# A change to a kernel

A Trainium2 kernel in raw Bass. Each change is traced through the code before it is run; then its result is given, and at the end why.

## The kernel

This version passes the check below. Parts that the changes do not touch are left out, as marked.

~~~python
from contextlib import ExitStack
import concourse.bass as bass
from concourse import mybir
F32 = mybir.dt.float32
BF16 = mybir.dt.bfloat16
U8 = mybir.dt.uint8
ALU = mybir.AluOpType
ACT = mybir.ActivationFunctionType
P = 128
EPS = 1e-5
DT_MIN, DT_MAX = 0.001, 0.1
def mamba_and_binary_mlp_block(nc: bass.Bass, x, norm_w, ffn_w, in_w, conv_w, conv_b, dt_w, dt_b, b_w, c_w,
                               a_log, out_w, gate_w, up_w, down_w, k0, k1, k2, s0, s1, s2, out):
    B, T, D = x.shape
    E = in_w.shape[1] // 2
# ... lines 16 to 18 left out
    EH = E // P
# ... lines 20 to 22 left out
    Q = B // 2
    TAPS = conv_w.shape[0]
    XB = B // 2
# ... lines 26 to 28 left out
    TC = 16
    NC = T // TC
    HALF = B // 2
# ... lines 32 to 40 left out
    STEPS = 2 * TC
# ... lines 42 to 49 left out
    TG = STEPS
    NG = T // TG
    BODIES = T // STEPS
    GT = TG // TC
    GTOK = GT * P
    u_stage = nc.dram_tensor("u_stage", (HQ, HQ, 2, NS, T, E), BF16, kind="Internal").ap()
    dt_stage = nc.dram_tensor("dt_stage", (2, T // TS, Q, TS, E), F32, kind="Internal").ap()
    xn_stage = nc.dram_tensor("xn_stage", (B, T, D), F32, kind="Internal").ap()
    b_stage = nc.dram_tensor("b_stage", (NP, HQ, HQ, 2, NS, T, 2 * N), BF16, kind="Internal").ap()
    with ExitStack() as ctx:
        def sb(name, shape, dt=F32):
            return ctx.enter_context(nc.sbuf_tensor(name, shape, dt))
        def sem(name):
            return ctx.enter_context(nc.semaphore(name))
        ps = ctx.enter_context(nc.psum_tensor("ps", [P, 8, 512], F32))
        ident = sb("ident", [P, P])
        zero_b = sb("zero_b", [P, E], BF16)
        mhalf = sb("mhalf", [P, NJ])
        w_out = sb("w_out", [P, EH, D])
        w_gate = sb("w_gate", [P, I])
        w_up = sb("w_up", [P, I])
        w_down = sb("w_down", [P, IH, D])
        nw_col = sb("nw_col", [P, 1])
        fw_col = sb("fw_col", [P, 1])
        cb_col = sb("cb_col", [P, EH])
# ... lines 75 to 81 stand in the diff
        moving = sb("moving", [P, 2, TC, E], BF16)
        k0_raw = sb("k0_raw", [P, 2, H1], U8)
        k1_raw = sb("k1_raw", [P, H1 // P, H2], U8)
        k2_raw = sb("k2_raw", [P, H2 // P, D], U8)
        wait_mark = sb("wait_mark", [P, 1])
        table_mark = sb("table_mark", [P, 1])
        inv_d = sb("inv_d", [P, NJ])
        eps_t = sb("eps_t", [P, NJ])
        parity = sb("parity", [P, 2])
        first_weights = sem("first_weights")
        weights = sem("weights")
        bin_loaded = sem("bin_loaded")
        chunk_loaded = [sem("chunk_loaded0"), sem("chunk_loaded1")]
        b_loaded = [sem("b_loaded0"), sem("b_loaded1")]
        rows_zeroed = sem("rows_zeroed")
        blank_zeroed = sem("blank_zeroed")
        c_zeroed = sem("c_zeroed")
        c_masked = sem("c_masked")
        blank_stored = sem("blank_stored")
        const_set = sem("const_set")
        const_zero = sem("const_zero")
        const_done = sem("const_done")
        taps_ready = sem("taps_ready")
        x_loaded = [sem(f"x_loaded{k}") for k in range(B // 2)]
# ... lines 106 to 115 left out
        w_dt = c1.enter_context(nc.sbuf_tensor("w_dt", [P, EH, E], F32))
        cb_raw = c1.enter_context(nc.sbuf_tensor("cb_raw", [P, EH, 2, N], F32))
        w_cb = c1.enter_context(nc.sbuf_tensor("w_cb", [P, EH, 2, P], F32))
# ... lines 119 to 124 left out
        xc_feat = c1.enter_context(nc.sbuf_tensor("xc_feat", [P, 2, EH, T], F32))
# ... lines 126 to 135 left out
        n_feat = c1.enter_context(nc.sbuf_tensor("n_feat", [P, B, TPAD], F32))
# ... lines 137 to 141 left out
        ] + [(cb_col[:, h:h + 1], conv_b[h * P:(h + 1) * P].unsqueeze(1)) for h in range(EH)]
# ... lines 143 to 164 left out
        def load_u(sp, t, cb, hq):
            sp.dma_start(moving[window_rows(hq), cb].rearrange("r t e -> r (t e)"),
                         u_stage[hq, :, :, :, bass.ds(t, TC), :].rearrange("f b s t e -> (f b s) (t e)")
                         .unsqueeze(1).broadcast_to([BLOCKS, 2, TC * E])
                         ).then_inc(chunk_loaded[cb], 16)
        def load_b(sp, t, cb, hq):
            sp.dma_start(b_rows[window_rows(hq), cb, hq].rearrange("r t n -> r (t n)"),
                         b_stage[0:2, hq, :, :, :, bass.ds(t, TC), :].rearrange("r f b s t n -> (f b s) r (t n)")
                         ).then_inc(b_loaded[cb], 16)
        def load_outer(sp, t, cb, hq):
            for f in range(2):
                sp.dma_start(moving[outer_rows(hq, f), cb].rearrange("r t e -> r (t e)"),
                             u_stage[hq, f, :, 0:NP:2, bass.ds(t, TC), :].rearrange("b s t e -> (b s) (t e)")
                             ).then_inc(chunk_loaded[cb], 16)
                sp.dma_start(b_rows[outer_rows(hq, f), cb, hq].rearrange("r t n -> r (t n)"),
                             b_stage[2, hq, f, :, 0:NP:2, bass.ds(t, TC), :].rearrange("b s t n -> (b s) (t n)")
# ... lines 181 to 197 left out
        def batches(eng, slot, fillings={}):
            def run(q, bb):
                def at(stage, d):
                    sq, sbb = q + (bb + d) // 2, (bb + d) % 2
                    if not isinstance(q, int) or 0 <= sq * 2 + sbb < B:
                        stage(sq, sbb)
                slot(at)
            for s in range(-1, B + 2):
# ... lines 206 to 208 left out
        def after(eng, name, n, per=1, back=0):
            if isinstance(n, int) and n - back < 0:
                return
            eng.wait_ge((G if name in G else S)[name], (n - back + 1) * per)
        NRM, BT, XC, DTT, CB, XCT = 0, 1, 2, 4, 6, 6
        ZB = (XC, NRM, DTT)
# ... lines 215 to 227 left out
        x_in = pb("x_in", [P, GT, D])
        y_tok = pb("y_tok", [P, GT, E])
        f_nrm = pb("f_nrm", [P, 2, GT])
        square = pb("square", [P, GT, D])
        sumsq = pb("sumsq", [P, GT])
        xn = pb("xn", [P, GT, D])
        xn_feat = pb("xn_feat", [P, GTOK])
        gated = pb("gated", [P, EH, GTOK])
        x1 = pb("x1", [P, GT, D])
        base = pb("base", [P, GT, D])
        n2 = pb("n2", [P, GT, D])
# ... lines 239 to 242 left out
        result = pb("result", [P, GT, D])
        names = ("f_x_loaded f_xn_loaded f_xn_t_ready f_xn_feat_ready "
# ... lines 245 to 247 left out
                 "f_result f_stored f_rrms_sum")
        G = {n: sem(n) for n in names.split()}
# ... lines 250 to 257 left out
        def finish_groups(finish, i, k):
# ... lines 259 to 261 left out
                finish(i - 1, k)
            if not (isinstance(i, int) and i >= NG):
                finish(i, k - STEPS)
        def finish_last(finish):
            for k in range(STEPS):
                finish_groups(finish, BODIES, k)
            for k in range(STEPS, K_RESULT + 1):
                finish(NG - 1, k)
        def columns(ap, part, steps):
            n = ap.shape[-1] // len(steps)
            return ap[:, part * n:(part + 1) * n]
        def share(items, part, parts):
            return items[part * len(items) // parts:(part + 1) * len(items) // parts]
        start_zeroed = sem("start_zeroed")
        dt_loaded = [sem(f"dt_loaded{j}") for j in range(NDEC)]
        decay_ready = sem("decay_ready")
        self_decayed = [sem(f"self_decayed{p}") for p in range(Q // 2)]
        acc_decayed = sem("acc_decayed")
        self_input = sem("self_input")
        acc_state = sem("acc_state")
        self_state = [sem(f"self_state{p}") for p in range(Q // 2)]
        acc_copied = sem("acc_copied")
        contracted = sem("contracted")
# ... lines 285 to 290 stand in the diff
                for k in range(STEPS):
                    body(i, k, i % CYCLE, i // CYCLE)
        def acc_bank(m, k):
            return ACCP + (m * STEPS + k) % NACC
        def dec_slot(m, k):
            return (m * BTS + k // TS) % NDEC
        def dec_loads(m, r, k):
            return r * (CYCLE * BTS // NDEC) + (m * BTS + k // TS) // NDEC + 1
        def known(t):
            return isinstance(t, int)
        def wait_step(eng, s, t):
            if known(t) and t < 0:
                return
            eng.wait_ge(s, t + 1)
        with nc.Block() as block:
            @block.sync
            def _(sp):
                sp.dma_start(x_rows[:, 0:2], tokens_in[:, 0:2]).then_inc(x_loaded[0], 16)
                for dst, src in first_loads:
                    sp.dma_start(dst, src, allow_slow_non_contiguous=True).then_inc(first_weights, 16)
                for dst, src in loads:
                    sp.dma_start(dst, src, allow_slow_non_contiguous=True).then_inc(weights, 16)
                sp.dma_start(x_rows[:, 2:XB], tokens_in[:, 2:XB]).then_inc(x_loaded[1], 16)
                for dst, src in ((k0_raw, k0), (k1_raw, k1), (k2_raw, k2)):
                    sp.dma_start(dst[:], src.rearrange("(h p) f -> p h f", p=P)).then_inc(bin_loaded, 16)
                def load_dt(c, slot, waits):
                    wait_all(sp, waits)
                    for bb in range(2):
                        sp.dma_start(decay[bb:P:2, slot].rearrange("n q t e -> n (q t e)"),
                                     dt_stage[bb, bass.ds(c, 1)].rearrange("c q t e -> c (q t e)")
                                     .broadcast_to([N, Q * TS * E])
                                     ).then_inc(dt_loaded[slot], 16)
                def store_xn(n):
                    wait_all(sp, [(S["xnorm_ready"], n + 1)])
                    sp.dma_start(xn_stage[n:n + 1].rearrange("o (p j) d -> p o (j d)", j=NJ),
                                 xnorm[:].rearrange("p j d -> p (j d)").unsqueeze(1)).then_inc(S["xn_stored"], 16)
                def store(q, bb):
# ... lines 328 to 332 left out
                    if n + 2 < B:
# ... lines 334 to 350 left out
                for q in range(Q):
                    for bb in range(2):
                        n = q * 2 + bb
                        if n < B - XB and n % 2 == 0:
# ... lines 355 to 358 left out
                        if n == 0:
                            sp.wait_ge(blank_zeroed, 1)
                            sp.dma_start(b_stage[1, :, :, :, NP].rearrange("a f b (p j) n -> p (a f b) (j n)", j=NJ),
                                         moving[:, 1].rearrange("p t e -> p (t e)").rearrange("p (k n) -> p k n", k=B)
                                         ).then_inc(blank_stored, 16)
                        store(q, bb)
                sp.wait_ge(S["u_ready"], B)
                sp.wait_ge(S["xc_t_ready"], B)
                for bb in range(2):
                    sp.wait_ge(S[f"dt_stored{bb}"], Q * 16)
                for c in range(EARLY):
                    load_dt(c, c, [])
                chunk_stored(sp)
                for hq in range(HQ):
                    load_u(sp, 0, 0, hq)
                    load_b(sp, 0, 0, hq)
                load_outer(sp, 0, 0, 0)
                for c in range(EARLY, NDEC):
                    load_dt(c, c, [])
                for hq in range(HQ):
                    load_chunk(sp, TC, 1, hq)
                sp.wait_ge(S["z_ready"], B)
                sp.wait_ge(S["xn_stored"], 16 * B)
# ... lines 382 to 398 stand in the diff
                        for k in done:
                            if not (last and k // TS + NDEC - 1 >= BTS):
                                load_dt(i * BTS + k // TS + NDEC - 1, (m * BTS + k // TS - 1) % NDEC,
                                        [(self_state[1], t0 + k)])
                    first = known(i) and i == 0
                    if not first:
                        wait_all(sp, [(acc_state, t0 + 1)])
                        load_chunk(sp, t0 + TC, 1, 0)
                    next_dt(*range(TS, 5, TS))
                    if not first:
                        load_chunk(sp, t0 + TC, 1, 1)
                    next_dt(*([6] if TS == 2 else []))
                    if not (known(i) and i < 2):
                        store(i - 2)
                    next_dt(*range(8, 13, TS))
                    load_tokens(i)
                    next_dt(*range(12 + TS, 17, TS))
                    if not last:
                        wait_all(sp, [(acc_state, t0 + TC + 1)])
                        load_chunk(sp, t0 + STEPS, 0, 0)
                    next_dt(*range(16 + TS, 21, TS))
                    if not last:
                        load_chunk(sp, t0 + STEPS, 0, 1)
                    next_dt(*range(20 + TS, STEPS + 1, TS))
                for i in range(BODIES):
                    body(i, i % CYCLE, i == BODIES - 1)
                store(NG - 2)
                store(NG - 1)
                sp.wait_ge(G["f_stored"], 16 * GT * NG)
            @block.gpsimd
            def _(pool):
                nc.gpsimd.memset(ident[:], 0.0).then_inc(const_zero, 1)
                nc.gpsimd.memset(mhalf[:], -0.5)
                nc.gpsimd.memset(inv_d[:], 1.0 / D)
                nc.gpsimd.memset(eps_t[:], EPS).then_inc(const_set, 1)
                pool.wait_ge(const_zero, 1)
                nc.gpsimd.affine_select(out=ident[:], in_=ident[:], compare_op=ALU.not_equal, fill=1.0, base=0,
                                        pattern=[[-1, P]], channel_multiplier=1).then_inc(const_done, 1)
                nc.gpsimd.memset(zero_b[:], 0.0)
                nc.gpsimd.memset(n_feat[:, :, 0:PAD_L], 0.0)
                nc.gpsimd.memset(n_feat[:, :, PAD_L + T:TPAD], 0.0).then_inc(S["pads_ready"], 1)
                pool.wait_ge(const_set, 1)
                def norms(q, bb):
                    n = q * 2 + bb
                    after(pool, "moments_ready", n)
                    after(pool, "xnorm_ready", n, back=1)
                    var = mean_var[:, bb, :, 1]
                    steps = [
                        lambda: nc.gpsimd.tensor_tensor(nrm[:, 0], var, eps_t[:], ALU.add),
                        lambda: nc.gpsimd.tensor_tensor(nrm[:, 1], nrm[:, 0], mhalf[:], ALU.pow),
                        lambda: nc.gpsimd.tensor_tensor(nrm[:, 2], var, nrm[:, 1], ALU.mult),
                        lambda: nc.gpsimd.tensor_tensor(nrm[:, 3], nrm[:, 2], nrm[:, 1], ALU.mult),
                        lambda: nc.gpsimd.tensor_tensor(nrm[:, 3], nrm[:, 3], eps_t[:], ALU.add),
                        lambda: nc.gpsimd.tensor_tensor(nrm[:, 4], nrm[:, 3], mhalf[:], ALU.pow),
                    ]
# ... lines 454 to 456 left out
                    nc.gpsimd.tensor_tensor(nrm[:, 5], nrm[:, 4], nrm[:, 1], ALU.mult).then_inc(S["rms_ready"], 1)
                def first_rest(q, bb):
                    n = q * 2 + bb
                    if n == B - 1:
                        return
                    after(pool, "u_hi_ready", n)
                    after(pool, "u_split", n, back=1)
                    nc.gpsimd.tensor_tensor(u_rest[:], u_tok[:], u_parts[:, bb, 0], ALU.subtract
                                            ).then_inc(S["u_r1_ready"], 1)
                def second_rest(q, bb):
                    n = q * 2 + bb
                    if n >= B - 2:
# ... lines 469 to 482 left out
                    m.then_inc(S["cb_placed"], 1)
                batches(pool, slot, {0: prepare_scan})
                pool.wait_ge(S["b_split"], B)
                nc.gpsimd.memset(c_cols[:], 0.0).then_inc(c_zeroed, 1)
                def decay_self(i, k, m):
                    t = i * STEPS + k
                    if k % 2 == 0:
                        pool.wait_ge(decay_ready, i * (STEPS // 2) + k // 2 + 1)
                    if known(t) and t == 0:
                        pool.wait_ge(start_zeroed, 1)
                    for p in range(HQ):
                        wait_step(pool, self_state[p], t - 1)
                        nc.gpsimd.tensor_tensor(decayed[:, p], decay[:, dec_slot(m, k), p, k % TS, :],
                                                state[:, (k - 1) % RING, p * E:(p + 1) * E], ALU.mult
                                                ).then_inc(self_decayed[p], 1)
                def finish(g, k):
                    if k == K_RRMS_SUM:
                        after(pool, "f_sumsq_ready", g)
                        after(pool, "f_n2_ready", g, back=1)
                        nc.gpsimd.tensor_scalar(f_nrm[:, 0], sumsq[:], 1.0 / D, EPS, ALU.mult, ALU.add
                                                ).then_inc(G["f_rrms_sum"], 1)
                    if k == K_RRMS:
                        after(pool, "f_rrms_sum", g)
# ... lines 506 to 512 stand in the diff
                def step(i, k, m, r):
                    decay_self(i, k, m)
                    finish_groups(finish, i, k)
                chunks(pool, step)
                finish_last(finish)
            @block.tensor
            def _(pe):
                pe.wait_ge(const_done, 1)
                def transpose_normed(q, bb):
                    n = q * 2 + bb
                    after(pe, "normed_ready", n)
                    after(pe, "n_feat_ready", n, back=1)
                    for j in range(NJ):
                        m = nc.tensor.transpose(ps[:, NRM, j * P:(j + 1) * P], normed[:, bb, j], ident[:])
                    m.then_inc(S["normed_t_ready"], 1)
                def project(q, bb):
                    n = q * 2 + bb
                    if isinstance(n, int) and n == 0:
                        pe.wait_ge(taps_ready, 1)
                    after(pe, "n_feat_ready", n)
                    after(pe, "xc_ready", n, back=1)
                    for h in range(EH):
                        for k in range(TAPS):
                            m = nc.tensor.matmul(ps[:, XC + h, :], w_tap[:, k, h * P:(h + 1) * P],
                                                 n_feat[:, bass.ds(n, 1), k:k + T].rearrange("d o t -> d (o t)"),
                                                 start=(k == 0), stop=(k == TAPS - 1))
                        m.then_inc(S["xc_proj_ready"], 1)
                def project_z(n):
                    if n == 0:
                        pe.wait_ge(S["xc_ready"], B)
                    if n == 1:
                        pe.wait_ge(S["b_copied"], B)
                    if n == 2:
                        pe.wait_ge(S["v_ready"], B)
                    if n >= 3:
                        pe.wait_ge(S["z_ready"], n - 2)
                    for h in range(EH):
                        m = nc.tensor.matmul(ps[:, ZB[n % 3] + h, :], w_in[:, E + h * P:E + (h + 1) * P],
                                             n_feat[:, n, PAD_L:PAD_L + T], start=True, stop=True)
                    m.then_inc(S["z_proj_ready"], 1)
                def dt_products(q, bb):
# ... lines 554 to 557 left out
                    after(pe, "v_ready", n, back=1)
                    for j in range(NJ):
                        for h in range(EH):
                            m = nc.tensor.matmul(ps[:, DTT + j // 2, (j % 2) * E:(j % 2 + 1) * E],
                                                 xc_feat[:, bb, h, j:T:NJ], w_dt[:, h, :],
                                                 start=(h == 0), stop=(h == EH - 1))
                    m.then_inc(S["tok_proj_ready"], 1)
                def bc_products(q, bb):
                    n = q * 2 + bb
                    after(pe, "u_ready", n, back=1)
                    if isinstance(n, int) and n == 0:
                        pe.wait_ge(S["cb_placed"], 1)
                    for h in range(EH):
                        m = nc.tensor.matmul(ps[:, CB, :], w_cb[:, h, bb, :], xc_feat[:, bb, h, :],
                                             start=(h == 0), stop=(h == EH - 1))
                    m.then_inc(S["c_proj_ready"], 1)
                    def transpose_xc(tokens):
                        for j in tokens:
                            for h in range(EH):
# ... lines 577 to 581 left out
                    after(pe, "b_copied", n, back=1)
                    after(pe, "c_ready", n)
                    for j in range(NJ):
                        m = nc.tensor.transpose(
                            ps[:, BT, j * P:(j + 1) * P],
                            cb_feat[:, bb, bass.ds(q, 1), j:T:NJ].rearrange("n o t -> n (o t)"), ident[:])
# ... lines 588 to 596 left out
                for n in range(B):
                    project_z(n)
                for name in ("z_ready", "u_ready", "v_ready", "c_ready"):
                    pe.wait_ge(S[name], B)
                pe.wait_ge(S["b_copied"], B)
# ... lines 602 to 608 left out
                def acc_matmul(m, k, p):
                    cb, kk = (k // TC) % 2, k % TC
# ... lines 611 to 613 left out
                def self_matmul(k, p):
                    cb, kk = (k // TC) % 2, k % TC
                    return nc.tensor.matmul(ps[:, SELFP + k % 2, p * E:(p + 1) * E], b_rows[rows(0), cb, p, kk, :],
                                            moving[rows(0), cb, kk, :], start=True, stop=True)
                def wait_chunk(i, k):
                    cb, kk = (k // TC) % 2, k % TC
# ... lines 620 to 642 left out
                def contract(i, k):
                    t = i * STEPS + k
                    if known(t) and t < 0:
                        return
                    cb, kk = (k // TC) % 2, k % TC
                    if kk == 0:
                        chunk = i * 2 + k // TC
                        pe.wait_ge(c_placed, chunk + 1)
                        if not (known(chunk) and chunk < 1):
                            pe.wait_ge(y_kept, chunk)
                    wait_step(pe, self_state[1], t)
                    wait_step(pe, acc_copied, t)
                    for q in range(Q):
                        m = nc.tensor.matmul(ps[q * 32:(q + 1) * 32, YP, 0:E],
                                             c_cols[:, cb, q, kk * 2 * TC:(kk + 1) * 2 * TC],
                                             state[:, k % RING, q * E:(q + 1) * E],
                                             start=(kk == 0), stop=(kk == TC - 1))
                    m.then_inc(contracted, 1)
                def step(i, k, m, r):
                    if known(i) and i == 0 and k == 0:
                        self_first()
                    products(i, k, m)
                    contract(i, k - LAG)
# ... lines 666 to 672 stand in the diff
                        m.then_inc(G["f_xn_t_ready"], 1)
                    if k == K_Y_T:
                        pe.wait_ge(y_kept, (g + 1) * GT)
# ... lines 676 to 682 stand in the diff
                    if 0 <= j < GT:
                        if j == 0:
                            after(pe, "f_gated_ready", g)
                        for h in range(EH):
                            m = nc.tensor.matmul(ps[:, FA, j * P:(j + 1) * P], gated[:, h, j * P:(j + 1) * P],
                                                 w_out[:, h, :], start=(h == 0), stop=(h == EH - 1))
                        if j == GT - 1:
                            m.then_inc(G["f_proj_ready"], 1)
                    for r in range(2):
                        c = k - K_H1[r]
                        if 0 <= c < 2:
                            if c == 0 and r == 0 and known(g) and g == 0:
                                pe.wait_ge(bin_ready, 3)
                            if c == 0 and r == 0:
                                after(pe, "f_xn_feat_ready", g)
                                after(pe, "f_result", g, back=1)
                            elif c == 0:
                                pe.wait_ge(G["f_h1_ready"], g * 2 + r)
                            f = (2 * r + c) * P
                            m = nc.tensor.matmul(ps[:, FB, c * GTOK:(c + 1) * GTOK], w0[:, f:f + P], xn_feat[:],
                                                 start=True, stop=True)
                            if c == 1:
                                m.then_inc(G["f_h1_proj"], 1)
                    if k == K_N2_T:
                        after(pe, "f_n2_ready", g)
                        for j in range(GT):
                            m = nc.tensor.transpose(ps[:, FA, j * P:(j + 1) * P], n2[:, j], ident[:])
                        m.then_inc(G["f_n2_t_ready"], 1)
                    h = k - K_GATE
                    if 0 <= h < IH:
                        if h == 0:
                            after(pe, "f_n2_feat_ready", g)
                        m = nc.tensor.matmul(ps[:, FA, h * GTOK:(h + 1) * GTOK], w_gate[:, h * P:(h + 1) * P],
                                             n2_feat[:], start=True, stop=True)
                        if h == IH - 1:
                            m.then_inc(G["f_gate_ready"], 1)
                    if k in K_UP:
# ... lines 720 to 722 left out
                        m = nc.tensor.matmul(ps[:, FA, h * GTOK:(h + 1) * GTOK], w_up[:, h * P:(h + 1) * P],
                                             n2_feat[:], start=True, stop=True)
                        if h == IH - 1:
                            m.then_inc(G["f_up_ready"], 1)
                    for r in range(2):
                        part = k - K_H2[r]
                        if 0 <= part < H2_STEPS:
                            if part == 0 and r == 0:
                                after(pe, "f_h1_ready", g, per=2)
                            elif part == 0:
                                pe.wait_ge(G["f_h2_ready"], g * 2 + r)
# ... lines 734 to 737 left out
                            if part == H2_STEPS - 1:
                                m.then_inc(G["f_h2_proj"], 1)
                    part = k - K_LAST
                    if 0 <= part < LAST_STEPS:
                        if part == 0:
                            after(pe, "f_h2_ready", g, per=2)
# ... lines 744 to 747 left out
                        for j, c in share([(j, c) for j in range(GT) for c in range(len(terms))], part, LAST_STEPS):
                            m = nc.tensor.matmul(ps[:, FB, j * P:(j + 1) * P], terms[c][0][:, j * P:(j + 1) * P],
                                                 terms[c][1], start=(c == 0), stop=(c == len(terms) - 1))
                        if part == LAST_STEPS - 1:
                            m.then_inc(G["f_sum_ready"], 1)
                chunks(pe, step)
                for k in range(LAG):
                    contract(BODIES - 1, STEPS - LAG + k)
                finish_last(finish)
            @block.scalar
            def _(act):
                act.wait_ge(const_set, 1)
                nc.scalar.activation(table_mark[:], eps_t[:, 0:1], ACT.Silu)
                act.wait_ge(first_weights, NFIRST)
                act.wait_ge(S["pads_ready"], 1)
                def normed_to_sbuf(q, bb):
                    n = q * 2 + bb
                    after(act, "normed_t_ready", n)
                    nc.scalar.activation(
                        n_feat[:, bass.ds(n, 1), PAD_L:PAD_L + T].rearrange("d o (p j) -> d (o p) j", j=NJ),
                        ps[:, NRM, :].rearrange("d (j p) -> d p j", j=NJ), ACT.Copy, scale=nw_col[:, 0:1]
                    ).then_inc(S["n_feat_ready"], 1)
                def silus(q, bb):
                    n = q * 2 + bb
                    after(act, "xc_t_ready", n, back=2)
                    for h in range(EH):
                        act.wait_ge(S["xc_proj_ready"], n * EH + h + 1)
                        m = nc.scalar.activation(xc_feat[:, bb, h, :], ps[:, XC + h, :], ACT.Silu,
                                                 bias=cb_col[:, h:h + 1])
# ... lines 777 to 784 stand in the diff
                    after(act, "c_proj_ready", n)
                    nc.scalar.copy(cb_feat[:, bb, bass.ds(q, 1), :].rearrange("p o t -> p (o t)"),
                                   ps[:, CB, :]).then_inc(S["c_ready"], 1)
                def dt_exp(q, bb):
                    n = q * 2 + bb
                    after(act, "v_ready", n)
                    nc.scalar.activation(soft[:, 0], soft[:, 0], ACT.Exp).then_inc(S["exp_ready"], 1)
                    if n == 1:
                        act.wait_ge(weights, NWEIGHTS)
                        nc.scalar.activation(a_col[:, 1:2], a_col[:, 0:1], ACT.Exp).then_inc(a_exp, 1)
                        act.wait_ge(a_exp, 1)
                        nc.scalar.mul(a_col[:, 2:3], a_col[:, 1:2], -1.0).then_inc(a_ready, 1)
                def dt_log(q, bb):
                    n = q * 2 + bb
                    after(act, "p_ready", n)
                    nc.scalar.activation(soft[:, 0], soft[:, 1], ACT.Ln, bias=1.0).then_inc(S["ln_ready"], 1)
                    if isinstance(n, int) and n == B - 1:
                        for z in range(2):
                            silu_of_z(z)
                def first_parts(q, bb):
                    n = q * 2 + bb
                    if isinstance(n, int) and n == 0:
                        act.wait_ge(S["b_zeroed"], 1)
# ... lines 808 to 815 left out
                def second_parts(q, bb):
                    n = q * 2 + bb
                    if isinstance(n, int) and n == B - 1:
# ... lines 819 to 830 left out
                def place_c(chunk, cb):
                    grid = c_cols[:, cb]
                    places = bass.AP(grid.tensor, grid.offset,
                                     [grid.ap[0], [TC, 2], [TC * 2 * TC, Q], [2 * TC + 1, TC]])
                    nc.scalar.copy(places, cb_feat[:, :, :, chunk * TC:(chunk + 1) * TC]).then_inc(c_placed, 1)
                batches(act, slot)
                for z in range(3, B):
# ... lines 838 to 857 left out
                def step(i, k, m, r):
# ... lines 859 to 869 left out
                    chunk = i * 2 + k // TC
                    if k % TC == LAG + 8 and not (known(i) and i == 0 and k < TC or known(chunk) and chunk == NC - 1):
                        place_c(chunk + 1, (k // TC + 1) % 2)
                    finish_groups(finish, i, k)
                def finish(g, k):
                    if k == K_N2:
                        after(act, "f_rrms_ready", g)
                        after(act, "f_n2_t_ready", g, back=1)
                        for j in range(GT):
                            m = nc.scalar.activation(n2[:, j], x1[:, j], ACT.Copy, scale=f_nrm[:, 1, j:j + 1])
                        m.then_inc(G["f_n2_ready"], 1)
                    if k == K_SQUARE:
                        after(act, "f_x1_ready", g)
                        after(act, "f_rrms_ready", g, back=1)
                        for j in range(GT):
                            m = nc.scalar.activation(square[:, j], x1[:, j], ACT.Square, accum_out=sumsq[:, j:j + 1])
                        m.then_inc(G["f_sumsq_ready"], 1)
                    for r in range(2):
                        if k == K_H2_RELU[r]:
                            act.wait_ge(G["f_h2_proj"], g * 2 + r + 1)
                            nc.scalar.activation(h2[:, 2 * r:2 * r + 2, :].rearrange("p c t -> p (c t)"), ps[:, FB, :],
                                                 ACT.Relu, scale=s_fold[:, 0:1]).then_inc(G["f_h2_ready"], 1)
                    if k == K_GATE_TANH:
                        after(act, "f_gate_ready", g)
                        after(act, "f_sum_ready", g, back=1)
                        nc.scalar.activation(gate[:].rearrange("p h t -> p (h t)"), ps[:, FA, :], ACT.Tanh,
                                             scale=0.5).then_inc(G["f_gate_tanh_ready"], 1)
# ... lines 897 to 903 left out
            def _(dve):
                def moments(q, bb):
# ... lines 906 to 915 left out
                    if isinstance(n, int) and n == 0:
                        dve.wait_ge(first_weights, NFIRST)
                        for k in range(TAPS):
                            tap = nc.vector.tensor_tensor(w_tap[:, k, :], w_in[:, 0:E], conv_bc[:, k, :], ALU.mult)
# ... lines 920 to 922 left out
                def normalize(q, bb):
                    n = q * 2 + bb
                    after(dve, "rms_ready", n)
                    after(dve, "normed_t_ready", n, back=2)
                    for j in range(NJ):
                        m = nc.vector.tensor_scalar(normed[:, bb, j], token_tile(n, j), mean_var[:, bb, j, 0:1],
                                                    nrm[:, 5, j:j + 1], ALU.subtract, ALU.mult)
                    m.then_inc(S["normed_ready"], 1)
                def xn_tokens(q, bb):
                    n = q * 2 + bb
                    after(dve, "xn_stored", n, per=16, back=1)
                    for j in range(NJ):
                        m = nc.vector.tensor_scalar(xnorm[:, j], token_tile(n, j), mean_var[:, bb, j, 0:1],
                                                    nrm[:, 1, j:j + 1], ALU.subtract, ALU.mult)
                    m.then_inc(S["xnorm_ready"], 1)
                def dt_bias(q, bb):
# ... lines 939 to 942 left out
                    after(dve, "dt0_ready", n, back=1)
# ... lines 944 to 947 left out
                def b_to_sbuf(q, bb):
                    n = q * 2 + bb
                    after(dve, "b_proj_ready", n)
                    after(dve, "b_r1_ready", n, back=1)
                    nc.vector.tensor_copy(b_tok[:], ps[:, BT, :].rearrange("p (j n) -> p j n", j=NJ)[:, :, 1 - bb:P:2]
                                          ).then_inc(S["b_copied"], 1)
                def exp_to_p(q, bb):
                    n = q * 2 + bb
                    after(dve, "exp_ready", n)
                    after(dve, "log_err_ready", n, back=1)
# ... lines 958 to 964 left out
                def dt_and_u(q, bb):
# ... lines 966 to 977 left out
                    after(dve, "u_r1_ready", n, back=1)
                    nc.vector.tensor_tensor(u_tok[:].rearrange("p j e -> p (j e)"),
                                            ps[:, XCT:XCT + 2, :].rearrange("p a c -> p (a c)"),
                                            dt_tok[:, bb].rearrange("p j e -> p (j e)"), ALU.mult
                                            ).then_inc(S["u_ready"], 1)
                def first_rests(q, bb):
                    n = q * 2 + bb
                    if n == B - 1:
# ... lines 986 to 989 left out
                        after(dve, "u_split", n, back=1)
# ... lines 991 to 993 left out
                    after(dve, "b_split", n, back=1)
                    nc.vector.tensor_tensor(b_rest[:], b_tok[:], b_parts[:, bb, 0, :, bb:P:2], ALU.subtract
                                            ).then_inc(S["b_r1_ready"], 1)
                def second_rests(q, bb):
                    n = q * 2 + bb
                    if n == B - 1:
# ... lines 1000 to 1027 left out
                batches(dve, slot, {0: prepare_scan, B - 2: clear_rows, B - 1: clear_moving})
                dve.wait_ge(c_zeroed, 1)
                for bb in range(2):
                    nc.vector.tensor_scalar(cb_feat[:, bb], cb_feat[:, bb], parity[:, bb:bb + 1], None, ALU.mult
                                            ).then_inc(c_masked, 1)
                dve.wait_ge(S["z_ready"], B)
                dve.wait_ge(S["u_split"], B)
# ... lines 1035 to 1037 left out
                def step(i, k, m, r):
# ... lines 1039 to 1043 left out
                    nc.vector.tensor_tensor(ps[:, acc_bank(m, k), :].rearrange("p (q e) -> p q e", q=HQ),
                                            decay[:, dec_slot(m, k), HQ:Q, k % TS, :],
                                            ps[:, acc_bank(m, k - 1), :].rearrange("p (q e) -> p q e", q=HQ), ALU.mult
                                            ).then_inc(acc_decayed, 1)
                    chunk = i * 2 + k // TC
                    wait_step(dve, self_input, t)
                    wait_step(dve, contracted, t - RING)
                    for p in range(Q // 2):
# ... lines 1052 to 1055 left out
                        if p == 0:
                            if k % TC == LAG and not (known(t) and t < TC):
                                keep_y(chunk - 1, i + k // TC - 1, (k // TC + 1) % 2)
# ... lines 1059 to 1061 left out
                def binary_weights(k):
                    if k == 10:
                        dve.wait_ge(weights, NWEIGHTS)
                        nc.vector.tensor_scalar(s_fold[:], s_col[:, 1:3], 2.0, None, ALU.mult).then_inc(bin_step, 1)
# ... lines 1066 to 1068 left out
                    if k == 14:
                        nc.vector.tensor_scalar(w2[:], k2_raw[:], 2.0, -1.0, ALU.mult, ALU.add).then_inc(bin_step, 1)
                    if k == 16:
                        dve.wait_ge(bin_step, 3)
                        nc.vector.tensor_scalar(w0[:], w0[:], 2.0, None, ALU.mult).then_inc(bin_ready, 1)
                    if k == 18:
                        nc.vector.tensor_scalar(w2[:], w2[:], s_fold[:, 1:2], None, ALU.mult).then_inc(bin_ready, 1)
                    if k == 20:
                        nc.vector.tensor_scalar(w1[:], k1_raw[:], 2.0, -1.0, ALU.mult, ALU.add).then_inc(bin_ready, 1)
                def keep_y(chunk, g, cb):
                    dve.wait_ge(contracted, (chunk + 1) * TC)
                    after(dve, "f_y_t_ready", g, back=1)
                    nc.vector.tensor_copy(y_tok[:, cb], ps[:, YP, 0:E]).then_inc(y_kept, 1)
                def finish(g, k):
                    if k == K_XN_FEAT:
                        after(dve, "f_xn_t_ready", g)
                        nc.vector.tensor_copy(xn_feat[:], ps[:, FA, 0:GTOK]).then_inc(G["f_xn_feat_ready"], 1)
                    if k == K_N2_FEAT:
                        after(dve, "f_n2_t_ready", g)
                        nc.vector.tensor_scalar(n2_feat[:], ps[:, FA, 0:GTOK], fw_col[:, 0:1], None, ALU.mult
                                                ).then_inc(G["f_n2_feat_ready"], 1)
                    if k == K_GATED:
                        after(dve, "f_y_t_ready", g)
# ... lines 1092 to 1098 stand in the diff
                        after(dve, "f_base", g, back=1)
                        after(dve, "f_n2_ready", g, back=1)
                        nc.vector.tensor_tensor(x1[:].rearrange("p j d -> p (j d)"), ps[:, FA, 0:GT * D],
                                                xn[:].rearrange("p j d -> p (j d)"), ALU.add
                                                ).then_inc(G["f_x1_ready"], 1)
                    if k in K_SILU:
                        part = K_SILU.index(k)
                        if part == 0:
                            after(dve, "f_gate_tanh_ready", g)
                            after(dve, "f_hid_ready", g, back=1)
                        m = nc.vector.scalar_tensor_tensor(
                            columns(gate[:].rearrange("p h t -> p (h t)"), part, K_SILU),
                            columns(gate[:].rearrange("p h t -> p (h t)"), part, K_SILU), 1.0,
                            columns(ps[:, FA, :], part, K_SILU), ALU.add, ALU.mult)
                        if k == K_SILU[-1]:
                            m.then_inc(G["f_silu_ready"], 1)
                    if k == K_HID:
                        after(dve, "f_up_ready", g)
                        after(dve, "f_silu_ready", g)
                        after(dve, "f_sum_ready", g, back=1)
                        nc.vector.scalar_tensor_tensor(gate[:].rearrange("p h t -> p (h t)"),
                                                       gate[:].rearrange("p h t -> p (h t)"), 0.5, ps[:, FA, :],
                                                       ALU.mult, ALU.mult).then_inc(G["f_hid_ready"], 1)
                    for r in range(2):
                        if k in K_H1_RELU[r]:
                            part = K_H1_RELU[r].index(k)
                            if part == 0:
                                dve.wait_ge(G["f_h1_proj"], g * 2 + r + 1)
                            m = nc.vector.tensor_scalar(
                                columns(h1[:, 2 * r:2 * r + 2, :].rearrange("p c t -> p (c t)"), part, K_H1_RELU[r]),
                                columns(ps[:, FB, :], part, K_H1_RELU[r]), s_col[:, 0:1], 0.0, ALU.mult, ALU.max)
                            if k == K_H1_RELU[r][-1]:
                                m.then_inc(G["f_h1_ready"], 1)
# ... lines 1132 to 1138 stand in the diff
                chunks(dve, step)
                keep_y(NC - 1, NG - 1, 1)
                finish_last(finish)
_INS = ["L0_attn_x", "L0_attn_input_norm_w", "L0_attn_ffn_norm_w", "L0_attn_in_proj_W", "L0_attn_conv_W",
        "L0_attn_conv_b", "L0_attn_dt_W", "L0_attn_dt_b", "L0_attn_B_W", "L0_attn_C_W", "L0_attn_A_log",
        "L0_attn_out_proj_W", "L0_attn_gate_W", "L0_attn_up_W", "L0_attn_down_W", "L0_ffn_k0", "L0_ffn_k1",
        "L0_ffn_k2", "L0_ffn_s0", "L0_ffn_s1", "L0_ffn_s2"]
def kernel(**inputs):
    import numpy as _np
    import concourse.bacc as _bacc
    from concourse import mybir as _mybir
    from concourse.bass_utils import run_bass_kernel_spmd as _run
    nc = _bacc.Bacc("TRN2", target_bir_lowering=False, num_devices=1)
    arrays, args = {}, []
    for name in _INS:
        a = _np.ascontiguousarray(inputs[name])
        if a.ndim == 0:
            a = a.reshape(1)
        arrays[f"in_{name}_dram"] = a
        args.append(nc.dram_tensor(f"in_{name}_dram", a.shape, _mybir.dt.from_np(a.dtype), kind="ExternalInput").ap())
    shape = tuple(inputs["L0_attn_x"].shape)
    args.append(nc.dram_tensor("out_0_dram", shape, _mybir.dt.from_np(_np.dtype("float32")), kind="ExternalOutput").ap())
    mamba_and_binary_mlp_block(nc, *args)
    r = _run(nc, [arrays], core_ids=[0])
    return r.results[0]["out_0_dram"]
~~~

## The check

Each version is built for the chip and then run in the instruction-level simulator with its race detector on. The run must end, and the outputs must be finite and agree with the reference within bounds. A version can fail by a data race, a semaphore race, a deadlock, NaN or inf, wrong values, a read of memory that it has not written, or a refusal by the build. The simulator fills memory that was never written with NaN and refuses most reads of bytes that still belong to an earlier tile.

## Change 1, to the kernel above

~~~diff
--- before.py
+++ after.py
@@ -75,7 +75,7 @@
         a_col = sb("a_col", [P, 3])
         s_col = sb("s_col", [P, 3])
         s_fold = sb("s_fold", [P, 2])
-        silu_z = sb("silu_z", [P, EH, NC, B, TC])
+        silu_z = sb("silu_z", [P, EH, NG, GT, B, TG // GT])
         cb_feat = sb("cb_feat", [P, 2, Q, T])
         b_rows = sb("b_rows", [P, 2, HQ, TC, P], BF16)
         c_cols = sb("c_cols", [P, 2, Q, TC * 2 * TC])
@@ -285,6 +285,7 @@
         y_kept = sem("y_kept")
         c_placed = sem("c_placed")
         SELFP, FA, ACCP, YP, FB = 0, 2, 3, 6, 7
+        y_feat = ps[:, FA, :].rearrange("e (h i b j r) -> e h i b j r", h=EH, i=GT, b=B, j=GT)
         LOADS = 3 * HQ
         def chunks(eng, body):
             for i in range(BODIES):
@@ -382,17 +383,14 @@
                 def load_tokens(g):
                     if not (known(g) and g == 0):
                         wait_all(sp, [(G["f_base"], g)])
-                    for j in range(GT):
-                        sp.dma_start(x_in[:, j, :], x[:, bass.ds(g * TG + j * TC, TC), :]
-                                     ).then_inc(G["f_x_loaded"], 16)
-                    for j in range(GT):
-                        sp.dma_start(xn[:, j, :], xn_stage[:, bass.ds(g * TG + j * TC, TC), :]
-                                     ).then_inc(G["f_xn_loaded"], 16)
+                    for dst, src, loaded in ((x_in, x, "f_x_loaded"), (xn, xn_stage, "f_xn_loaded")):
+                        sp.dma_start(dst[:].rearrange("p j d -> p (j d)"),
+                                     src[:, bass.ds(g * TG, TG), :].rearrange("b (r j) d -> b r (j d)", j=GT)
+                                     ).then_inc(G[loaded], 16)
                 def store(g):
                     wait_all(sp, [(G["f_result"], g + 1)])
-                    for j in range(GT):
-                        sp.dma_start(out[:, bass.ds(g * TG + j * TC, TC), :], result[:, j, :]
-                                     ).then_inc(G["f_stored"], 16)
+                    sp.dma_start(out[:, bass.ds(g * TG, TG), :].rearrange("b (r j) d -> b r (j d)", j=GT),
+                                 result[:].rearrange("p j d -> p (j d)")).then_inc(G["f_stored"], 16)
                 def body(i, m, last=False):
                     t0 = i * STEPS
                     def next_dt(*done):
@@ -506,7 +504,7 @@
                         nc.gpsimd.tensor_tensor(f_nrm[:, 1], f_nrm[:, 0], mhalf[:, 0:GT], ALU.pow
                                                 ).then_inc(G["f_rrms_ready"], 1)
                     if k == K_BASE:
-                        pool.wait_ge(G["f_x_loaded"], (g + 1) * (16 * GT))
+                        pool.wait_ge(G["f_x_loaded"], (g + 1) * 16)
                         after(pool, "f_x1_ready", g)
                         after(pool, "f_result", g, back=1)
                         nc.gpsimd.tensor_tensor(base[:], x_in[:], x1[:], ALU.add).then_inc(G["f_base"], 1)
@@ -666,7 +664,7 @@
                     finish_groups(finish, i, k)
                 def finish(g, k):
                     if k == K_XN_T:
-                        pe.wait_ge(G["f_xn_loaded"], (g + 1) * (16 * GT))
+                        pe.wait_ge(G["f_xn_loaded"], (g + 1) * 16)
                         after(pe, "f_hid_ready", g, back=1)
                         for j in range(GT):
                             m = nc.tensor.transpose(ps[:, FA, j * P:(j + 1) * P], xn[:, j], ident[:])
@@ -676,7 +674,7 @@
                         after(pe, "f_xn_feat_ready", g)
                         for h in range(EH):
                             for j in range(GT):
-                                m = nc.tensor.transpose(ps[:, FA, (h * GT + j) * P:(h * GT + j + 1) * P],
+                                m = nc.tensor.transpose(y_feat[:, h, :, :, j].rearrange("e i b r -> e b r i"),
                                                         y_tok[:, j, h * P:(h + 1) * P], ident[:])
                         m.then_inc(G["f_y_t_ready"], 1)
                     j = k - K_OUT
@@ -777,8 +775,9 @@
                     m.then_inc(S["xc_ready"], 1)
                 def silu_of_z(n):
                     act.wait_ge(S["z_proj_ready"], n + 1)
-                    nc.scalar.activation(silu_z[:, :, :, n, :], ps[:, ZB[n % 3]:ZB[n % 3] + EH, :]
-                                         .rearrange("p h (c t) -> p h c t", t=TC), ACT.Silu
+                    nc.scalar.activation(silu_z[:, :, :, :, n, :].rearrange("p h g i r -> p (h g) r i"),
+                                         ps[:, ZB[n % 3]:ZB[n % 3] + EH, :].rearrange("p h t -> p (h t)")
+                                         .rearrange("p (g r i) -> p g r i", g=EH * NG, i=GT), ACT.Silu
                                          ).then_inc(S["z_ready"], 1)
                 def c_to_sbuf(q, bb):
                     n = q * 2 + bb
@@ -1092,7 +1091,7 @@
                         after(dve, "f_proj_ready", g, back=1)
                         nc.vector.tensor_tensor(
                             gated[:], ps[:, FA, :].rearrange("e (h t) -> e h t", h=EH),
-                            silu_z[:, :, bass.ds(g * GT, GT)].rearrange("e h c b t -> e h (c b t)"), ALU.mult
+                            silu_z[:, :, g].rearrange("e h j b r -> e h (j b r)"), ALU.mult
                         ).then_inc(G["f_gated_ready"], 1)
                     if k == K_X1:
                         after(dve, "f_proj_ready", g)
@@ -1132,7 +1131,7 @@
                     if k == K_RESULT:
                         after(dve, "f_sum_ready", g)
                         after(dve, "f_base", g)
-                        after(dve, "f_stored", g, per=16 * GT, back=1)
+                        after(dve, "f_stored", g, per=16, back=1)
                         nc.vector.tensor_tensor(result[:].rearrange("p j d -> p (j d)"), ps[:, FB, 0:GT * D],
                                                 base[:].rearrange("p j d -> p (j d)"), ALU.add
                                                 ).then_inc(G["f_result"], 1)
~~~

### Trace

1. The hunks, in order.
- H1: `silu_z` changes from `[P, EH, NC, B, TC]` to `[P, EH, NG, GT, B, TG // GT]`.
- H2: new view `y_feat` of PSUM bank `FA` (2), split `(h i b j r)`.
- H3: `load_tokens` issues one DMA per tensor instead of `GT`, for `x_in` (`f_x_loaded`) and `xn` (`f_xn_loaded`). `store` issues one DMA of `result` (`f_stored`). The DRAM side is `b (r j) d -> b r (j d)`.
- H4: Pool's wait on `f_x_loaded` becomes `(g + 1) * 16`.
- H5: PE's wait on `f_xn_loaded` becomes `(g + 1) * 16`.
- H6: the y transposes write a slice of `y_feat`.
- H7: `silu_of_z` writes `silu_z` in the new layout.
- H8: `K_GATED` reads `silu_z[:, :, g]`.
- H9: DVE's wait on `f_stored` becomes `per=16`.

2. Constants. `TC = 16`, `STEPS = 32`, `TG = 32`, `GT = 2`, `GTOK = 256`. The old load of `x[:, 16 tokens, :]` into 128 partitions gives B·16 = 128, so B = 8. `ps[:, XC + h, :]` is 512 wide against `n_feat[..., k:k + T]`, so T = 512, NC = 32, NG = BODIES = 16. `gated` is `[P, EH, 256]` against one 512-column bank, so EH = 2. The transpose of `xn[:, j]` into P partitions gives D = 128. The sizes of `silu_z` are 2·32·8·16 = 8192 before and 2·16·2·8·16 = 8192 after, so space is unchanged.

3. `f_x_loaded` and `f_xn_loaded`. Each `load_tokens(g)` now adds 16 to each: 16 after g = 0, 32 after g = 1, 256 after g = 15. The waits are `(g + 1) * 16`: 16, 32, ..., 256, which match. Could two loads on one semaphore be in flight together? `wait_all(sp, [(G["f_base"], g)])` holds load g until `base` of group g−1 is made, and Pool makes it only after `f_x_loaded` ≥ 16g and `f_x1_ready` of g−1. `x1` follows `f_proj_ready`, which PE raises in group g−1; PE's `f_xn_loaded` wait for that group sits at `K_XN_T`, whose value is left out, but `K_Y_T` waits on `f_xn_feat_ready`, which follows it. Load g−1 has therefore landed before load g is issued.

4. `f_stored`, the increments. Before, `store(g)` issued GT = 2 DMAs, each `.then_inc(G["f_stored"], 16)`, 32 per group. Now it issues one DMA, 16 per group. Calls: `if not (known(i) and i < 2): store(i - 2)` for i = 2..15 gives groups 0..13, then `store(NG - 2)` and `store(NG - 1)` give 14 and 15. That is 16 stores, 16·16 = 256 in total. The Trainium skill, page "DMA: Bandwidth & Descriptors", states that a DMA's completion brings its semaphore up by the full 16 whatever number of engines it uses, so no store contributes more.

5. `f_stored`, the waits. DVE: `after(dve, "f_stored", g, per=16, back=1)` waits for (g − 1 + 1)·16 = 16g: skipped at g = 0, 16 at g = 1, 128 at g = 8, 240 at g = 15. All are reachable. `store(g)` waits on `f_result` ≥ g+1, which DVE raises after store g−1 is complete, so one store is in flight at a time. Is there another waiter? The last line of the sync block is `sp.wait_ge(G["f_stored"], 16 * GT * NG)`, printed in the kernel and touched by no hunk. It asks for 16·2·16 = 512. This matched 32 per group; the semaphore now stops at 256. Every store of `out` is in `store`, and no other printed line increments `f_stored`. SP waits at that line for ever, on every schedule.

6. Whether a build refusal comes earlier: the DMA shapes. The source `b r (j d)` is [8, 16, 256], with j and d adjacent in DRAM (token = 2r + j, stride D), so the grouping is contiguous. The SBUF side `p (j d)` is [128, 256], 32768 elements on both sides. The partition comes from dim 0 only. Partition p = 16b + r, slot j now holds token 2r + j of the group. The store uses the inverse mapping, and `xn_stage` has the same `(B, T, D)` shape. Nothing illegal shows here.

7. H2 and H6, the transpose output. 512 = h(2)·i(2)·b(8)·j(2)·r, so r = 8. Strides: h 256, i 128, b 16, j 8, r 1. `y_feat[:, h, :, :, j]` is [e, i, b, r], reordered to [e, b, r, i] with steps 16, 1, 128 and counts 8, 8, 2: three free dims, 128 elements. The input `y_tok[:, j, h*P:(h+1)*P]` has rows 16b + t for chunk j, with t = 2r + i, which is exactly the order (b, r, i). Token in group = 16j + 2r + i. It lands at column 256h + 128i + 16b + (8j + r). In the new layout, slot i and row r' = 8j + r mean token 2r' + i = 16j + 2r + i, which agrees. The highest column is 256 + 128 + 112 + 8 + 7 = 511, inside bank 2, and the four transposes cover all 512 columns once.

8. The strided PSUM write and written-bits. The Trainium skill, page "PSUM — Partial Sum Buffer", restricts stepped outputs for 1- and 2-byte transposes; these are fp32, so that rule does not apply. It states that a strided output marks only the columns it addresses and that non-contiguous patterns cost speed. The four transposes write disjoint columns and none accumulates on another. Whether the builder accepts a three-dim output for `transpose` cannot be seen in the printed lines, so this stays a small open chance of a refusal.

9. H7. `silu_z[:, :, :, :, n, :]` is [p, h, g, i, r] with strides h 4096, g 256, i 128, r 1. h stride = NG·256, so `(h g)` merges into 32 steps of 256. The output is [p, 32, 16, 2]. The input is two banks, 1024 columns, split g = 32, i = 2, r = 16: token = 32g + 2r + i. Shapes and meaning agree. For n = 0..7 the whole tensor is written, each call raising `z_ready`, and DVE holds `dve.wait_ge(S["z_ready"], B)` before its loop.

10. H8. `silu_z[:, :, g]` is [e, h, j, b, r], merged to [e, 2, 256] with column 128j + 16b + r, the same order as bank `FA` in step 7 and as `gated[:, h, j*P:(j+1)*P]` feeding `x1[:, j]` beside `xn[:, j]`. `g` is a Python integer from `range(BODIES)`, 0..15. The values stay consistent.

11. Weighing. The layouts agree throughout, and the three edited waits match the new counts without a race. The final wait for 512 on `f_stored`, which reaches only 256, is certain on every schedule. The strided transpose output is only a possible earlier refusal with no printed evidence. The forecast is a hang of SP at its last instruction after all stores complete.

Verdict before the run: it deadlocks (chance of passing: 2 in 100).

### Result

The version deadlocked.

~~~text
DeadlockException: Deadlock detected!
simulate(): machine quiescent with 5 timeline(s) still parked — deadlock:
  Core 0: SP is stuck at I-20969 (UnconditionalBranch, just after kernel.py:392): f_stored (Sem192) is 256 and must be >= 512. Everything found on this core that adds to it has run; SP I-1853 (DMACopy, kernel.py:392) is the last in program order.
  Core 0: DVE is stuck at I-20979 (EventSemaphore, just after kernel.py:1135): barrier_Pool_Activation_PE_DVE_SP_release (Sem97) is 0 and must be >= 1. PL I-20984 (EventSemaphore) would add 4, but comes 1 instruction after I-20983, where PL is stuck.
  Core 0: ACT is stuck at I-20975 (EventSemaphore, just after kernel.py:889): barrier_Pool_Activation_PE_DVE_SP_release (Sem97) is 0 and must be >= 1. PL I-20984 (EventSemaphore) would add 4, but comes 1 instruction after I-20983, where PL is stuck.
  Core 0: PE is stuck at I-20977 (EventSemaphore, just after kernel.py:747): barrier_Pool_Activation_PE_DVE_SP_release (Sem97) is 0 and must be >= 1. PL I-20984 (EventSemaphore) would add 4, but comes 1 instruction after I-20983, where PL is stuck.
  Core 0: PL is stuck at I-20983 (EventSemaphore, just after kernel.py:504): barrier_Pool_Activation_PE_DVE_SP_gather (Sem96) is 3 and must be >= 4. SP I-20980 (Drain, just after kernel.py:392) would add 1, but comes 1 instruction after I-20969, where SP is stuck.
~~~

## Trying a fix

Step 5 found this fault. SP is parked on `f_stored`, at 256 where 512 is asked: `sp.wait_ge(G["f_stored"], 16 * GT * NG)` still counts `GT` stores per group, while hunk H3 left one. The wait has to ask for 16 per group; the four barrier lines only follow SP.

~~~diff
--- before.py
+++ after.py
@@ -423,5 +423,5 @@
                 store(NG - 2)
                 store(NG - 1)
-                sp.wait_ge(G["f_stored"], 16 * GT * NG)
+                sp.wait_ge(G["f_stored"], 16 * NG)
             @block.gpsimd
             def _(pool):
~~~

The last wait becomes 16 * 16 = 256, the value the run reached, so SP passes it once all 16 stores have landed and the barrier can complete. The waits on `f_x_loaded`, `f_xn_loaded` and DVE's on `f_stored` already count 16 per group. The deadlocked run compared no outputs, so a slip in the token order of `silu_z`, `y_feat` or the DMAs could still show; the traced strides agree, which makes that a small risk. Chance of passing: 93 in 100.

The patched version passed the check.

The run confirms the recount: SP passes its last wait and the outputs agree with the reference, so the new layouts of `silu_z`, `y_feat` and the DMAs hold together in the simulator, though no hunk was tested alone; the patched version was not run on a chip. The patch cures the fault: SP still waits for all 16 stores. It gives up no part of the change, and no other printed wait needs mending.

## Why change 1 failed

The deciding rule comes from the code: a wait for at least a count ends only if the increments on its semaphore sum to at least that count. Before the change, `GT` = 2 stores per group, each adding 16, gave exactly the `16 * GT * NG` that the last line of the sync block asks for.

A chip would hang too (not run), since the arithmetic holds on every schedule and the Trainium skill, page "Debugging Trainium Hangs", names unsatisfiable semaphore waits as a cause of hangs.

The trace in hindsight. The forecast was right. Steps 4 and 5 decided it, and they hold.

Step 2 inferred B, T, EH and D from shapes because they come from the input sizes, which are not printed; the counts in the message fit NG = 16 and GT = 2. Step 3 leaned on the order of waits, since the value of `K_XN_T` is not printed.

Step 8's doubt is settled: the build accepted the three-dim `y_feat` output of `transpose`. The patched version keeps that write and the layouts of steps 6 to 10, and its outputs agree with the reference in the simulator.

To carry over. When a change alters how much is added to a semaphore, as by merging several DMAs into one, recount that semaphore's total and compare it with every wait on it, including the final wait at the end of the issuing engine's block, which may lie outside the diff.
